# A change to a kernel

A Trainium2 kernel in raw Bass. Each change is traced through the code before it is run; then its result is given, and at the end why.

## The inputs

From the reference program:

~~~python
kernel_name = 'mk_audio_tower_d2_tok_aud1d768_r4_3a85e2'
~~~

The reference program's inputs, by name, type and shape:

~~~text
x: float32 [32, 20000]
L0_tok_mel_filters: float32 [40, 51]
L0_tok_dct: float32 [13, 40]
L0_tok_w_proj: float32 [13, 192]
L0_tok_b_proj: float32 [192]
L0_attn_w_qkv: float32 [192, 2304]
L0_attn_b_qkv: float32 [2304]
L0_attn_reattn_weights: float32 [12, 64, 64]
L0_attn_w_out: float32 [768, 192]
L0_attn_b_out: float32 [192]
L0_ffn_Wqkv: float32 [192, 576]
L0_ffn_Wproj: float32 [192, 192]
L0_ffn_Wrouter: float32 [192, 8]
L0_ffn_W1: float32 [8, 192, 768]
L0_ffn_W2: float32 [8, 768, 192]
L0_ffn_ln1_g: float32 [192]
L0_ffn_ln1_b: float32 [192]
L0_ffn_ln2_g: float32 [192]
L0_ffn_ln2_b: float32 [192]
L1_attn_Wq: float32 [192, 192]
L1_attn_Wk: float32 [192, 192]
L1_attn_Wv: float32 [192, 192]
L1_attn_Wo: float32 [192, 192]
L1_attn_anchor_w: float32 [6, 32, 6]
L1_attn_anchors: float32 [6, 6]
L1_attn_lam: float32 [6]
L1_ffn_moe0_W1: float32 [192, 768]
L1_ffn_moe0_b1: float32 [768]
L1_ffn_moe0_W2: float32 [768, 192]
L1_ffn_moe0_b2: float32 [192]
L1_ffn_A1_W: float32 [5, 192, 768]
L1_ffn_A1_b: float32 [5, 768]
L1_ffn_A2_W: float32 [5, 768, 192]
L1_ffn_A2_b: float32 [5, 192]
L1_ffn_G_W: float32 [6, 192, 2]
L1_ffn_mids: int32 [64]
~~~

## The kernel

This version passes the check below. Parts that the changes do not touch are left out, as marked.

~~~python
from contextlib import ExitStack
import numpy as np
import concourse.bass as bass
from concourse import mybir
F32 = mybir.dt.float32
I32 = mybir.dt.int32
U32 = mybir.dt.uint32
ALU = mybir.AluOpType
ACT = mybir.ActivationFunctionType
AX = mybir.AxisListType
CLIPS, SAMPLES = 32, 20000
FRAME, STEP = 100, 160
# ... lines 13 to 17 left out
NB = 4
GROUPS = CLIPS // NB
# ... lines 20 to 22 left out
E = 8
TOKENS = CLIPS * T
# ... lines 25 to 33 left out
class Attn:
    def __init__(self, index, heads, hd, slot, n, owners):
        self.index, self.heads, self.hd, self.slot, self.n = index, heads, hd, slot, n
        per = 128 // slot
        self.tiles = [min(per, heads - t * per) * slot for t in range(-(-heads // per))]
        self.qk = sum(self.tiles)
        self.inner = heads * hd
# ... lines 41 to 61 left out
        self.before = (0, 0, 0)
    def count(self, fills):
        own = [self.owners[n] for _, n in fills]
        return np.array([len(own), own.count("dve"), own.count("act")])
    def base(self, place, g):
# ... lines 67 to 70 left out
        upto = upto + self.count(o["start"])
        if place == "first":
            return upto, 0 * upto
        upto = upto + self.count(o["first"])
        mid = self.count(o["mid"])
# ... lines 76 to 80 left out
        return upto + self.count(o["last"]), 0 * upto
    def total(self):
        return self.base("tail", 0)[0] + self.count(self.order["tail"])
    def head(self, unit, bank, i):
# ... lines 85 to 88 left out
        return tile * (128 // self.slot) + rg, tile, rg * self.slot
    def osb_view(self, osb, unit):
        n = self.n[unit]
        if self.index == 0:
            v = osb[0:T, 0:768].rearrange("p (i k d) -> p k i d", k=2, d=self.hd)
            return v[:, :, 3 * unit:3 * unit + 3, :]
        v = osb[0:T, 0:4 * self.hd * 3].rearrange("p (i u k d) -> p u k i d", u=2, k=2, d=self.hd)
# ... lines 96 to 98 left out
        self.eng, self.sem, self.base, self.n, self.i, self.per = eng, sem, 0, 0, None, 0
# ... lines 100 to 104 left out
    def after(self, ins):
        ins.then_inc(self.sem, 1)
        self.n += 1
        if self.i is None:
            self.base += 1
            self.eng.wait_ge(self.sem, self.base)
        else:
            self.eng.wait_ge(self.sem, self.base - self.start * self.per + self.i * self.per + self.n)
def wait(eng, sem, count):
    if not isinstance(count, (int, np.integer)) or count > 0:
        eng.wait_ge(sem, int(count) if isinstance(count, np.integer) else count)
def layers():
# ... lines 117 to 121 left out
    out, before = [], np.zeros(3, int)
    for i, (heads, hd, slot, n) in enumerate([(12, 64, 64, [3, 3]), (12, 16, 32, [3, 3]), (6, 32, 32, [2, 1])]):
        a = Attn(i, heads, hd, slot, n, owners[i])
        a.before = before
        before = a.total()
        out.append(a)
    return out
LAYERS = layers()
# ... lines 130 to 132 left out
def constants():
    c = {}
    c["ident"] = np.eye(128)
# ... lines 136 to 155 left out
def build(nc, A, out):
    cols, ncols = const_columns()
    with ExitStack() as ctx:
        def sb(name, shape, dt=F32):
            return ctx.enter_context(nc.sbuf_tensor(name, shape, dt))
        def sem(name):
            return ctx.enter_context(nc.semaphore(name))
        routed = nc.dram_tensor("routed_rows", (E * REGION, D), F32).ap()
        expert_out = nc.dram_tensor("expert_rows", (TILES * 128, D), F32).ap()
        cst = sb("cst", [128, ncols])
        hid = sb("hid", [128, CLIPS, D])
# ... lines 167 to 182 left out
        hot = sb("hot", [128, 2, CLIPS, E])
        gap = sb("gap", [128, CLIPS])
        pos = sb("pos", [128, 2, CLIPS])
        wgt = sb("wgt", [128, 2, CLIPS])
        run = sb("run", [128, E])
# ... lines 188 to 190 left out
        padrow = sb("padrow", [1, E], I32)
# ... lines 192 to 197 left out
        shift = sb("shift", [128, CLIPS])
        ps = ctx.enter_context(nc.psum_tensor("ps", [128, 8, 512], F32))
        def const(name, p=128):
            a, n = cols[name]
            return cst[0:p, a:a + n]
        ident = const("ident")
# ... lines 204 to 206 left out
        QT = region3[:, 0:750].rearrange("p (m t) -> p m t", t=T)
        KT = region3[:, 750:1500].rearrange("p (m t) -> p m t", t=T)
# ... lines 209 to 215 left out
        xres = region3[:, 6800:6800 + CLIPS * D].rearrange("p (b d) -> p b d", b=CLIPS)
        xrow = region3[:, 12944:12944 + NB * D].rearrange("p (b d) -> p b d", b=NB)
        w_l2 = region3[:, 6800:6800 + 1536]
        got = region3[:, 8400:8400 + 8 * D].rearrange("p (s b d) -> p s b d", s=2, b=NB)
        tabf = region3[0:1, 10000:10000 + 3 * (TILES + LOADED) * E].rearrange("p (k x) -> p k x", k=3)
        LW = [
            (w0a, w0b, [wo0[:, j, :] for j in range(6)]),
            (w_l1[:, 0:960], w_l1[0:DB, 960:1920], [w_l1[:, 1920:2112], w_l1[0:DB, 2112:2304]]),
            (w_l2[:, 0:576], w_l2[0:DB, 576:1152], [w_l2[:, 1152:1344], w_l2[0:DB, 1344:1536]]),
# ... lines 225 to 251 left out
        clsa = region3[:, 3800:3800 + NCLS * CLIPS].rearrange("p (i b) -> p i b", i=NCLS)
        clsb = region3[0:DB, 4000:4000 + NCLS * CLIPS].rearrange("p (i b) -> p i b", i=NCLS)
        clsh = region3[0:CLIPS, 4200:4200 + NCLS * D].rearrange("p (i d) -> p i d", i=NCLS)
        clsact = region3[:, 5400:5400 + NEXP * FJ * 96].rearrange("p (e j x) -> p e j x", e=NEXP, j=FJ)
        clso = region3[0:CLIPS, 8300:8300 + 2 * NCLS * D].rearrange("p (i s d) -> p i s d", i=NCLS, s=2)
        gate = region3[0:CLIPS, 10700:10800]
# ... lines 258 to 270 left out
        s_w2 = sem("layer2_weights_loaded")
# ... lines 272 to 292 left out
        s_res = sem("bias_added_to_residual")
# ... lines 294 to 298 left out
        s_exp = sem("probs_ready")
        s_pt = sem("probs_transposed_in_psum")
        s_ptc = sem("probs_transposed_in_sbuf")
        s_o = sem("heads_out_in_psum")
        s_on = sem("heads_out_normalized")
        s_ot = sem("heads_out_transposed_in_psum")
        s_otc = sem("heads_out_transposed_in_sbuf")
        s_y = sem("attention_out_in_psum")
        s_hup = sem("attention_out_taken")
        s_r = sem("routing_matmuls_done")
        s_rt = sem("routing_bank_taken")
        s_hot = sem("one_hots_ready")
# ... lines 311 to 316 stand in the diff
        s_ld = [sem(f"tile_loaded_{k}") for k in range(2)]
        s_mt = sem("tile_transposed_in_psum")
        s_mtc = sem("tile_transposed_in_sbuf")
        s_m1p = sem("expert_hidden_in_psum")
        s_gel = sem("expert_gelu_ready")
        s_gt = sem("expert_gelu_transposed_in_psum")
        s_gtc = sem("expert_gelu_transposed_in_sbuf")
        s_m2p = sem("expert_out_in_psum")
        s_ys = sem("expert_out_in_sbuf")
        s_st = [sem(f"tile_stored_{k}") for k in range(2)]
        s_idy = sem("gather_rows_ready")
        s_got = [sem(f"expert_rows_gathered_{k}") for k in range(2 * NB)]
# ... lines 329 to 350 left out
        def settled(eng, place=0):
# ... lines 352 to 360 left out
        def taken_upto(eng, a, place, g, k, who):
            base, per = a.base(place, g)
            n = int(base[who])
            if k >= 0:
                n += int(a.count(a.order[place][:k + 1])[who])
            elif k == -2:
                n -= int(a.count([(0, clip_fills(a)[-1])])[who])
            wait(eng, (None, s_xd, s_xc)[who], n + (int(per[who]) * g if per[who] else 0))
        def clip_fills(a):
            return [n for _, n in a.order["start"]]
# ... lines 371 to 379 left out
        def took_last(eng, a, place, g, b, name):
# ... lines 381 to 384 left out
            else:
                names = clip_fills(a)
                later = a.count([(0, n) for n in names[names.index(name) + 1:]])
                if name in "xqk":
                    later = later + a.count([(3, "ct")]) * (a.index == 1)
# ... lines 390 to 393 left out
        NORMS = [0, GROUPS, 4 * GROUPS, 5 * GROUPS]
        def norm(a, place, g, which):
            n = NORMS[a.index]
            if a.index != 1:
                return n + (1 if place == "start" else g + 2)
            if place == "start":
                return n + dict(own=1, next=2)[which]
            if place == "first":
                return n + dict(own=3, next=4)[which]
            if place == "mid":
                return n + 3 * g + dict(own=2, route=3, next=4)[which]
            return n + 3 * (GROUPS - 1) + (2 if place == "last" else 3)
        def norm_of(a, place, g):
            if place == "start" or place == "first":
                return norm(a, "start", 0, "next")
            if a.index != 1:
                return NORMS[a.index] + g + 1
            return NORMS[1] + 3 * g + 1
        def routed_group(place, g):
            return GROUPS - 1 if place == "tail" else g - 1
        def vview(a):
            return Vr[0:T, 0:a.heads * (a.hd + 1)].rearrange("p (h x) -> p h x", h=a.heads)
# ... lines 416 to 424 left out
        def heads_out(a, s):
            n = a.n[s % 2]
            return ps[0:T, 6, 0:2 * n * (a.hd + 1)].rearrange("p (k i x) -> p k i x", k=2, i=n)
# ... lines 428 to 436 left out
        def _(sp):
            sp.dma_start(cst[:, :], A["consts"]).then_inc(s_const, 16)
            sp.dma_start(melw, A["melw"]).then_inc(s_tokw, 16)
            sp.dma_start(dct, A["dct"]).then_inc(s_tokw, 16)
            sp.dma_start(wproj, A["wproj"]).then_inc(s_tokw, 16)
            sp.dma_start(dft, A["dft"]).then_inc(s_tokw, 16)
            sp.dma_start(frames, A["frames"]).then_inc(s_frames, 16)
            sp.dma_start(rows[:, :], A["rows"].partition_broadcast(128)).then_inc(s_cols, 16)
            sp.dma_start(colsm[:, 0:42], A["cols"]).then_inc(s_cols, 16)
            sp.dma_start(region1[:, 0:384], A["reat"]).then_inc(s_reat, 16)
            sp.dma_start(region1[:, 384:384 + 28], A["anchor"]).then_inc(s_anc, 16)
            sp.dma_start(w0a, A["w0a"]).then_inc(s_w0, 16)
            sp.dma_start(w0b, A["w0b"]).then_inc(s_w0, 16)
            sp.dma_start(region2[:, 4608:5760], A["wo0"]).then_inc(s_w0, 16)
            sp.dma_start(w_l1[:, :], A["w1"]).then_inc(s_w1, 16)
            sp.wait_ge(s_set, 1)
            sp.dma_start(m1a, A["m1a"]).then_inc(s_m1, 16)
# ... lines 454 to 469 stand in the diff
            load_tile(0, 0)
            load_tile(1, 1)
# ... lines 472 to 477 stand in the diff
                    load_tile(2 * i + par + LOADED, par)
                    sp.wait_ge(s_ys, 2 * i + par + 1)
                    sp.dma_start(expert_out[bass.ds((2 * i + par) * 128, 128), :],
                                 ys[:, par, :]).then_inc(s_st[par], 16)
            for par in range(2):
                sp.wait_ge(s_ld[par], 16 * (TILES + LOADED) // 2)
            sp.wait_ge(s_m2p, TILES)
            sp.dma_start(region1[:, 0:7680], A["a1"]).then_inc(s_f1, 16)
            sp.dma_start(region1[:, 7680:7680 + 2 * FF + FJ * D], A["f"]).then_inc(s_f1, 16)
            sp.dma_start(a2, A["a2"]).then_inc(s_f2, 16)
            sp.dma_start(rows2, A["rows2"].partition_broadcast(128)).then_inc(s_f2, 16)
            sp.wait_ge(s_hup, 3 * CLIPS)
            sp.dma_start(region3[:, 10800:10880], A["lastcols"]).then_inc(s_f2, 16)
# ... lines 491 to 502 left out
        def mixture_tensor(pe, mm):
            pe.wait_ge(s_m1, 32)
            pe.wait_ge(s_m2, 16)
            pe.wait_ge(s_tab, 1)
            def turn_rows(par, i):
                pe.wait_ge(s_ld[par], 16 * (i + 1))
                nc.tensor.transpose(ps[:, 0, 0:128], xs[:, par, 0:DA], ident)
                nc.tensor.transpose(ps[0:DB, 0, 128:256], xs[:, par, DA:D], ident).then_inc(s_mt, 1)
            def expert_of(t):
                return pe.value_load(tab[0:1, 1, bass.ds(t, 1)], min_val=0, max_val=E - 1)
            def hidden(par, half, e):
                o = ps[:, 1 + 2 * par + half, 0:384]
                mm(o, xsT[:, par, 0:128], m1a[:, bass.ds(e * FF + half * 384, 384)], True, False)
                last = mm(o, xsT[0:DB, par, 128:256], m1b[:, bass.ds(e * FF + half * 384, 384)], False, True)
                if half:
                    last.then_inc(s_m1p, 1)
            def tile(i, par):
# ... lines 520 to 527 left out
                for j in range(FJ):
                    last = nc.tensor.transpose(ps[:, 5 + j // 3, (j % 3) * 128:(j % 3 + 1) * 128],
                                               act1[:, par, j * 128:(j + 1) * 128], ident)
# ... lines 531 to 535 left out
                for j in range(FJ):
                    last = mm(ps[:, 7, 0:D], act1T[:, par, j * 128:(j + 1) * 128],
                              m2[:, bass.ds(e * (FJ * D) + j * D, D)], j == 0, j == FJ - 1)
                last.then_inc(s_m2p, 1)
            turn_rows(0, 0)
            pe.wait_ge(s_mtc, 1)
            turn_rows(1, 0)
            e = expert_of(0)
            hidden(0, 0, e)
            hidden(0, 1, e)
            tile(0, 0)
            tile(0, 1)
            with pe.Fori(1, TILES // 2) as i:
                tile(i, 0)
                tile(i, 1)
        @block.tensor
# ... lines 552 to 557 stand in the diff
            pe.wait_ge(s_set, 1)
            mm(ps[:, 6, 0:6], const("pair"), column(HSC, 6)).then_inc(s_hsum, 1)
            pe.wait_ge(s_set, 2)
            pe.wait_ge(s_frames, 16)
            with pe.Fori(0, GROUPS) as g:
                mm(ps[0:2 * BINS, 0, 0:GT], dft, frames[:, bass.ds(g * GT, GT)]).then_inc(s_dft, 1)
                pe.wait_ge(s_pow, g + 1)
                mm(ps[0:MELS, 1, 0:GT], melw, power).then_inc(s_mel, 1)
                pe.wait_ge(s_log, g + 1)
                pe.wait_ge(s_hid, g)
                for b in range(NB):
                    last = mm(ps[0:T, 2 + b // 2, (b % 2) * D:(b % 2 + 1) * D],
                              logmel[:, b * T:(b + 1) * T], combined)
                last.then_inc(s_tok, 1)
            def project(a, place, g, b, name):
                bank = fill(a, place, b, name)[1]
                wa, wb, _ = LW[a.index]
# ... lines 575 to 579 left out
                if name == "x":
                    later, at = (0, 0) if place == "start" else following(b)
                    pe.wait_ge(s_xn, norm(a, place, g, "next") if later else norm_of(a, place, g))
                    nc.tensor.transpose(ps[0:DA, bank, 0:T], xn[0:T, at, 0:DA], ident[0:T, 0:T])
                    last = nc.tensor.transpose(ps[0:DB, bank, 128:128 + T], xn[0:T, at, DA:D], ident[0:T, 0:T])
                elif name[0] in "qk":
                    took(pe, a, place, g, b, "x")
                    for j, tile in enumerate(tiles_of(a, name)):
# ... lines 588 to 590 left out
                        mm(o, wa[:, c:c + w], xa, True, False)
                        last = mm(o, wb[:, c:c + w], xb, False, True)
                elif name[0] == "v":
# ... lines 594 to 596 left out
                    mm(o, xa, wa[:, c:c + w], True, False)
                    last = mm(o, xb, wb[:, c:c + w], False, True)
                elif name in ("ra", "rb"):
                    if name == "ra":
                        pe.wait_ge(s_xn, norm(a, place, g, "route"))
                    c, w = (0, DA) if name == "ra" else (DA, DB)
                    for i in range(NB):
                        last = nc.tensor.transpose(ps[0:w, bank, i * T:(i + 1) * T],
                                                   xrow[0:T, i, c:c + w], ident[0:T, 0:T])
                elif name == "lg":
                    took(pe, a, place, g, 2, "ra")
                    took(pe, a, place, g, 2, "rb")
                    for i in range(NB):
                        o = ps[0:T, bank, i * E:(i + 1) * E]
                        mm(o, rTa[:, i * T:(i + 1) * T], column(ROUT_A, E), True, False)
                        last = mm(o, rTb[:, i * T:(i + 1) * T], column(ROUT_B, E, DB), False, True)
                else:
                    pe.wait_ge(s_hot, routed_group(place, g) + 1)
                    picked = route[0:T, 0:NB * E]
                    mm(ps[0:T, bank, 0:NB * E], const("before", T)[:, 0:T], picked)
                    last = mm(ps[0:T, bank, NB * E:2 * NB * E], const("ones", T)[:, 0:T], picked)
                last.then_inc(s_x, 1)
            def scores(a, place, g, s):
                step = (a.index * GROUPS + g) * UNITS
                b = s // 2
                for kind in "qk":
                    name = kind + str(s % 2) if a.halves == 2 else kind
                    if place == "start":
                        took(pe, a, place, g, 0, name)
                    elif a.halves == 2 or s % 2 == 0:
                        took_last(pe, a, place, g, b, name)
                wait(pe, s_sub, step + s)
                for i in range(a.n[s % 2]):
# ... lines 630 to 636 stand in the diff
                clip = (a.index * GROUPS + g) * NB
                def probs_transposed(s):
                    pe.wait_ge(s_exp, step + s + 1)
                    wait(pe, s_ptc, step + s)
                    if s % 2 == 0:
                        wait(pe, s_otc, clip + b)
                    for k in range(2):
                        for i in range(a.n[s % 2]):
                            last = nc.tensor.transpose(ps[0:T, 4 + k, i * T:(i + 1) * T],
                                                       probs(a, s)[:, k, i, :], ident[0:T, 0:T])
                    last.then_inc(s_pt, 1)
                def heads(s):
                    pe.wait_ge(s_ptc, step + s + 1)
# ... lines 650 to 654 left out
                    for k in range(2):
                        for i in range(a.n[s % 2]):
                            h, _, _ = a.head(s % 2, k, i)
                            last = mm(heads_out(a, s)[:, k, i, :], probsT(a, s)[:, k, i * T:(i + 1) * T],
                                      vview(a)[:, h, :])
                    last.then_inc(s_o, 1)
                def projections(slot):
                    for name in a.slots[slot] if more else []:
# ... lines 663 to 682 left out
                projections(3)
                pe.wait_ge(s_on, step + s + 2)
                for j, (c, w) in enumerate(out_runs(a)):
                    last = nc.tensor.transpose(ps[0:w, 4 + j // 3, (j % 3) * T:(j % 3 + 1) * T],
                                               osb[0:T, c:c + w], ident[0:T, 0:T])
                last.then_inc(s_ot, 1)
                projections(4)
                if routing and b == 2:
                    project(a, place, g, b, "lg")
                pe.wait_ge(s_otc, clip + b + 1)
                wait(pe, s_hup, clip + b)
                for j, (c, w) in enumerate(out_runs(a)):
# ... lines 695 to 701 stand in the diff
                if a.index == 2:
                    mixture_tensor(pe, mm)
# ... lines 704 to 709 stand in the diff
                for b in range(NB):
                    clip_body(a, "first", 0, b, True)
                with pe.Fori(1, GROUPS - 1) as g:
                    for b in range(NB):
                        clip_body(a, "mid", g, b, True)
                for b in range(NB):
                    clip_body(a, "last", GROUPS - 1, b, b < NB - 1)
                for b, name in a.order["tail"]:
                    project(a, "tail", GROUPS - 1, b, name)
            pe.wait_ge(s_f1, 32)
            pe.wait_ge(s_f2, 48)
            pe.wait_ge(s_hup, 3 * CLIPS)
            def turned(g):
                pe.wait_ge(s_xn, NORMS[3] + g + 1)
                for k, c, w in ((0, 0, DA), (1, DA, DB)):
                    for b in range(NB):
                        last = nc.tensor.transpose(ps[0:w, 4 + k, b * T:(b + 1) * T],
                                                   xn[0:T, b, c:c + w], ident[0:T, 0:T])
                last.then_inc(s_lx, 1)
            def last_group(g, more):
                pe.wait_ge(s_lxd, g + 1)
                for j in range(FJ):
                    wait(pe, s_fg, g * FJ + j - 1)
                    mm(ps[:, j % 2, 0:GT], f1a[:, j * 128:(j + 1) * 128], xTa[:, :], True, False)
                    mm(ps[:, j % 2, 0:GT], f1b[:, j * 128:(j + 1) * 128], xTb[:, :], False, True).then_inc(s_fh, 1)
# ... lines 735 to 737 left out
                for b in range(NB):
                    wait(pe, s_ft, g * NB + b - 1)
                    for j in range(FJ):
                        last = mm(ps[0:T, 6 + b % 2, 0:D], actF[:, j, b * T:(b + 1) * T],
# ... lines 742 to 749 left out
            for i in range(NCLS):
                mm(ps[0:CLIPS, 4, 2 * i:2 * i + 2], clsa[:, i, :], gwa[:, 2 * i:2 * i + 2], True, False)
                last = mm(ps[0:CLIPS, 4, 2 * i:2 * i + 2], clsb[:, i, :], gwb[:, 2 * i:2 * i + 2], False, True)
            last.then_inc(s_cgate, 1)
            for e in range(NEXP):
# ... lines 755 to 758 left out
                for j in range(FJ):
                    o = ps[:, 2 * (e % 2) + j // 3, (j % 3) * 96:(j % 3) * 96 + n * CLIPS]
                    stop = first + step * (n - 1) + 1
                    c = e * FF + j * 128
                    mm(o, a1a[:, c:c + 128], clsa[:, first:stop:step, :], True, False)
                    last = mm(o, a1b[:, c:c + 128], clsb[:, first:stop:step, :], False, True)
                last.then_inc(s_ch, 1)
            pe.wait_ge(s_cg, NEXP)
            pe.wait_ge(s_ft, CLIPS)
            for i in range(NCLS):
                if i >= 2:
                    pe.wait_ge(s_ct, i - 1)
                for s in range(2):
                    e, f = PAIR[i][s], PAIR[i][1 - s]
                    at = SERVES[e].index(i) * CLIPS
                    for j in range(FJ):
                        c = (f * FJ + j) * D
                        last = mm(ps[0:CLIPS, 6 + i % 2, s * D:(s + 1) * D], clsact[:, e, j, at:at + CLIPS],
# ... lines 777 to 779 left out
        def _(act):
# ... lines 781 to 787 left out
            def evict(a, place, g, b, name):
# ... lines 789 to 795 left out
                elif name[0] in "qk":
                    dst = QT if name[0] == "q" else KT
# ... lines 798 to 800 left out
                    else:
                        for j, tile in enumerate(tiles):
                            w = a.tiles[tile]
                            src = ps[0:w, bank, j * T:(j + 1) * T]
                            if a.index == 0:
                                last = nc.scalar.activation(QT[:, tile, :], src, ACT.Identity,
# ... lines 807 to 809 left out
                else:
                    src = ps[0:T, bank, 0:a.inner].rearrange("p (h x) -> p h x", h=a.heads)
                    last = nc.scalar.copy(vview(a)[:, :, 0:a.hd], src)
                last.then_inc(s_xc, 1)
            def exp(a, g, s):
# ... lines 815 to 817 left out
                nc.scalar.activation(p, p, ACT.Exp,
                                     scale=1.0 if a.index == 2 else float(a.hd) ** -0.5).then_inc(s_exp, 1)
            def clip_body(a, place, g, b, more):
                step = (a.index * GROUPS + g) * UNITS
                clip = (a.index * GROUPS + g) * NB
                def evictions(slot):
                    for name in a.slots[slot] if more else []:
# ... lines 825 to 844 left out
                else:
                    for j, (_, w) in enumerate(out_runs(a)):
# ... lines 847 to 856 left out
            for a in LAYERS:
                if a.index == 0:
                    act.wait_ge(s_cols, 32)
                if a.index == 2:
                    act.wait_ge(s_tab, 1)
# ... lines 862 to 883 left out
            for e in range(NEXP):
                act.wait_ge(s_ch, e + 1)
                n = len(SERVES[e]) * CLIPS
# ... lines 887 to 894 left out
        def _(dve):
# ... lines 896 to 916 left out
            V.tensor_copy(run[:, :], const("region"))
# ... lines 918 to 924 left out
            def measure(count, src):
                wait(dve, s_xn, count - 1)
                settled(nc.vector)
                for b in range(NB):
                    last = V.bn_stats(stats[0:T, b, :], src(b))
                ch.after(last)
                settled(nc.vector)
                for b in range(NB):
                    last = V.bn_aggr(mv[0:T, b, :], stats[0:T, b, :])
                last.then_inc(s_var, 1)
            def apply(count, src, dst):
                dve.wait_ge(s_rstd, count)
                for b in range(NB):
                    last = V.tensor_scalar(dst(b), src(b), mv[0:T, b, 0:1], rstd[0:T, b:b + 1],
                                           ALU.subtract, ALU.mult)
                last.then_inc(s_xn, 1)
            def hid_of(g):
                return lambda b: hid[0:T, g * NB + b, :]
            def xres_of(g):
                return lambda b: xres[0:T, g * NB + b, :]
            def xn_of(b):
                return xn[0:T, b, :]
            def evict(a, place, g, b, name):
# ... lines 948 to 965 left out
                elif name == "ct":
                    V.tensor_copy(table(5)[:, 0:E], run[0:T, :])
                    last = V.tensor_copy(route[0:T, 9 * NB * E:11 * NB * E], ps[0:T, bank, 0:2 * NB * E])
                elif name[0] == "k":
                    tiles = tiles_of(a, name)
                    if a.index == 0:
                        n, t0 = len(tiles), tiles[0]
                        last = V.tensor_tensor(KT[:, t0:t0 + n, :],
                                               ps[:, bank, 0:n * T].rearrange("p (m t) -> p m t", m=n),
                                               column(BK + t0, n).unsqueeze(2).to_broadcast([128, n, T]), ALU.add)
                    else:
                        for j, tile in enumerate(tiles):
                            w = a.tiles[tile]
                            last = V.tensor_scalar(KT[0:w, tile, :], ps[0:w, bank, j * T:(j + 1) * T],
                                                   float(a.hd) ** -0.5, column(ANC + tile, 1, w),
                                                   ALU.mult, ALU.add)
                else:
                    n = a.heads // a.halves
                    half, w = int(name[1]), n * a.hd
                    src = ps[0:T, bank, 0:w].rearrange("p (h x) -> p h x", h=n)
                    dst = vview(a)[:, half * n:(half + 1) * n, 0:a.hd]
# ... lines 987 to 1000 left out
            def clip_body(a, place, g, b, more):
# ... lines 1002 to 1004 left out
                ahead = place != "last"
                routing = a.index == 1 and place != "first"
                def evictions(slot):
                    for name in a.slots[slot] if more else []:
                        evict(a, place, g, b, name)
                def heads_normalized(s):
                    n = a.n[s % 2]
                    dve.wait_ge(s_o, step + s + 1)
                    o = heads_out(a, s)
                    r = rsum[0:T, s % 2, 0:2 * n].rearrange("p (k i) -> p k i", k=2)
                    wait(dve, s_on, step + s - 1)
                    ch.after(V.reciprocal(r, o[:, :, :, a.hd]))
                    wait(dve, s_ot, clip + b)
                    V.tensor_tensor(a.osb_view(osb, s % 2), o[:, :, :, 0:a.hd],
                                    r.unsqueeze(3).to_broadcast([T, 2, n, a.hd]), ALU.mult).then_inc(s_on, 1)
                if routing and b == 3:
                    evict(a, place, g, 2, "lg")
                if more:
# ... lines 1023 to 1036 stand in the diff
                        measure(norm(a, place, g, "route"), xres_of(routed_group(place, g)))
                    if b == 3:
                        took(dve, a, place, g, 2, "lg")
# ... lines 1040 to 1053 stand in the diff
                heads_normalized(s + 1)
                if more:
                    less_max(a, g, s + 2)
                evictions(3)
                evictions(4)
                dve.wait_ge(s_y, clip + b + 1)
                if a.index == 0:
                    dve.wait_ge(s_res, g + 1)
                dst = xres[0:T, g * NB + b, :] if a.index == 1 else hid[0:T, g * NB + b, :]
                V.tensor_tensor(dst, ps[0:T, 7, 0:D], dst, ALU.add).then_inc(s_hup, 1)
# ... lines 1064 to 1069 stand in the diff
                if routing and b == 1:
                    for k in range(2 * NB):
                        wait(dve, s_scat[k], 16 * routed_group(place, g))
                    apply(norm(a, place, g, "route"), xres_of(routed_group(place, g)), xrow_of)
                if routing and b == 3:
                    evict(a, place, g, 3, "ct")
                    took(dve, a, place, g, 3, "ct")
                    rows_found(routed_group(place, g))
            def xrow_of(b):
                return xrow[0:T, b, :]
            def table(k, n=NB * E):
                return route[0:T, k * NB * E:k * NB * E + n]
            def per_expert(x):
# ... lines 1083 to 1105 left out
            def rows_found(g):
                before, totals, base = table(9), per_expert(table(10)), per_expert(table(5))
                for b in range(1, NB):
                    ch.after(V.tensor_tensor(base[:, b, :], base[:, b - 1, :], totals[:, b - 1, :], ALU.add))
                ch.after(V.tensor_tensor(run[0:T, :], base[:, NB - 1, :], totals[:, NB - 1, :], ALU.add))
                ch.after(V.tensor_tensor(table(6), table(5), before, ALU.add))
                for k, h in ((0, first), (1, other)):
                    ch.after(V.tensor_tensor(table(2), table(6), h, ALU.mult))
                    ch.after(V.tensor_reduce(number, per_expert(table(2)), AX.X, ALU.add))
                    V.tensor_copy(pos[0:T, k, bass.ds(g * NB, NB)], number)
                    last = V.tensor_copy(idx[0:T, k, :], number)
                    if k == 0:
                        ch.after(last)
                last.then_inc(s_idx, 1)
            def tables():
# ... lines 1121 to 1127 stand in the diff
                ch.after(V.tensor_reduce(tiles, sp8, AX.X, ALU.add))
                ch.after(V.tensor_copy(end, tiles))
                for e in range(1, E):
                    ch.after(V.tensor_tensor(end[:, e:e + 1], end[:, e:e + 1], end[:, e - 1:e], ALU.add))
                ch.after(V.tensor_tensor(adjust, end, tiles, ALU.subtract))
                start = tiles
                ch.after(V.tensor_copy(start, adjust))
                ch.after(V.scalar_tensor_tensor(adjust, adjust, 128.0, const("region", T), ALU.mult, ALU.subtract))
                n = TILES + LOADED
                shape = [1, n, E]
                def grid(x):
                    return x.rearrange("p (t e) -> p t e", t=n)
                t_ = grid(const("tile", 1))
# ... lines 1141 to 1151 left out
                V.tensor_copy(tab[0:1, 1, :], work2[:, :, 0]).then_inc(s_tab, 1)
                for k in range(2):
                    big = spread[P, :].rearrange("p (b e) -> p b e", b=CLIPS)
                    ch.after(V.tensor_tensor(big, hot[P, k, :, :],
                                             adjust.unsqueeze(1).to_broadcast([T, CLIPS, E]), ALU.mult))
# ... lines 1157 to 1185 left out
            def gather_rows(g):
                V.tensor_copy(idy[0:T, :, :], pos[0:T, :, bass.ds(g * NB, NB)]).then_inc(s_idy, 1)
            def mix(g):
                for k in range(2):
                    for b in range(NB):
                        dve.wait_ge(s_got[k * NB + b], 16 * (g + 1))
                        h = hid[0:T, g * NB + b, :]
                        last = V.scalar_tensor_tensor(h, got[0:T, k, b, :], wgt[0:T, k, bass.ds(g * NB + b, 1)],
                                                      h, ALU.mult, ALU.add)
                    if k == 0:
                        ch.after(last)
                ch.after(last)
            for a in LAYERS:
                if a.index == 2:
                    tables()
                    mixture()
                    dve.wait_ge(s_m2p, TILES)
                    dve.wait_ge(s_res, 2 * GROUPS)
                dve.wait_ge(s_hid, GROUPS)
                if a.index:
# ... lines 1206 to 1218 stand in the diff
                    measure(n, hid_of(0))
                    apply(n, hid_of(0), xn_of)
                for name in clip_fills(a):
                    evict(a, "start", 0, 0, name)
                less_max(a, 0, 0)
                for b in range(NB):
                    clip_body(a, "first", 0, b, True)
                with dve.Fori(1, GROUPS - 1) as g:
                    ch.enter(g, CHAIN[a.index], 1)
                    for b in range(NB):
                        clip_body(a, "mid", g, b, True)
                    ch.leave(GROUPS - 2)
                for b in range(NB):
                    clip_body(a, "last", GROUPS - 1, b, b < NB - 1)
                if a.index == 1:
                    g = GROUPS - 1
                    dve.wait_ge(s_hup, (GROUPS + g + 1) * NB)
                    measure(norm(a, "tail", g, "route"), xres_of(g))
                    for k in range(2 * NB):
                        dve.wait_ge(s_scat[k], 16 * g)
                    apply(norm(a, "tail", g, "route"), xres_of(g), xrow_of)
                    evict(a, "tail", g, 2, "ra")
                    evict(a, "tail", g, 2, "lg")
                    took(dve, a, "tail", g, 2, "lg")
                    one_hots(g)
# ... lines 1244 to 1249 stand in the diff
                dve.wait_ge(s_lx, g + 1)
                V.tensor_copy(xTa[:, :], ps[:, 4, 0:GT])
                ch.after(V.tensor_copy(xTb[:, :], ps[0:DB, 5, 0:GT]))
                V.tensor_copy(clsa[:, :, bass.ds(g * NB, NB)],
                              xTa[:, :].rearrange("p (b t) -> p t b", t=T)[:, 0:NCLS, :]).then_inc(s_lxd, 1)
                V.tensor_copy(clsb[:, :, bass.ds(g * NB, NB)],
                              xTb[:, :].rearrange("p (b t) -> p t b", t=T)[:, 0:NCLS, :]).then_inc(s_cls, 1)
            def last_group(g, more):
                if more:
                    n = NORMS[3] + g + 2
                    measure(n, hid_of(g + 1))
                    dve.wait_ge(s_lx, g + 1)
                    apply(n, hid_of(g + 1), xn_of)
                    rows_turned(g + 1)
                dve.wait_ge(s_res, 2 * GROUPS + g + 1)
                for b in range(NB):
# ... lines 1266 to 1273 stand in the diff
                ch.enter(g, CHAIN[3], 1)
                last_group(g, True)
                ch.leave(GROUPS - 2)
            last_group(GROUPS - 1, False)
            def pairs(c):
                return gate[:, c:c + 12].rearrange("p (i s) -> p i s", s=2)
            def wide(x):
                return x.unsqueeze(2).to_broadcast([CLIPS, NCLS, 2])
            dve.wait_ge(s_cgate, 1)
            logits = ps[0:CLIPS, 4, 0:12].rearrange("p (i s) -> p i s", s=2)
            top, total, least = gate[:, 32:38], gate[:, 40:46], gate[:, 48:54]
            ch.after(V.tensor_reduce(top, logits, AX.X, ALU.max))
            V.tensor_tensor(pairs(0), logits, wide(top), ALU.subtract).then_inc(s_csub, 1)
# ... lines 1287 to 1298 left out
            for i in range(NCLS):
                dve.wait_ge(s_cy, i + 1)
                for s in range(2):
                    c = (1 + PAIR[i][1 - s]) * D
                    last = V.tensor_tensor(clso[:, i, s, :], ps[0:CLIPS, 6 + i % 2, s * D:(s + 1) * D],
                                           rows2[0:CLIPS, c:c + D], ALU.add)
# ... lines 1305 to 1314 left out
        def _(pool):
# ... lines 1316 to 1321 left out
            def deviations(count):
                pool.wait_ge(s_var, count)
                ch.after(G.tensor_tensor(rstd[0:T, :], mv[0:T, :, 1], const("eps", T), ALU.add))
                G.tensor_tensor(rstd[0:T, :], rstd[0:T, :], const("half", T), ALU.pow).then_inc(s_rstd, 1)
            def gather(g):
                pool.wait_ge(s_idy, g + 1)
                settled(nc.gpsimd, 0)
                for k in range(2):
                    for b in range(NB):
# ... lines 1331 to 1333 left out
                        ).then_inc(s_got[k * NB + b], 16)
            def add_rows(g, x):
                four = hid[0:T, bass.ds(g * NB, NB), :]
                G.tensor_tensor(four, four, x, ALU.add).then_inc(s_res, 1)
            def with_bias(g, count):
                pool.wait_ge(s_xn, count)
                settled(nc.gpsimd, 1)
                add_rows(g, rows[0:T, D:2 * D].unsqueeze(1).to_broadcast([T, NB, D]))
            def scatter(g):
                pool.wait_ge(s_idx, g + 1)
                settled(nc.gpsimd, 2)
                for k in range(2):
                    for b in range(NB):
                        G.indirect_dma_start(
                            out=routed, in_=xrow[0:T, b, :], in_offset=None,
                            out_offset=bass.IndirectOffsetOnAxis(ap=idx[0:T, k, b:b + 1], axis=0),
                        ).then_inc(s_scat[k * NB + b], 16)
            def group_body(a, place, g):
                if a.index == 0:
                    if place != "last":
# ... lines 1354 to 1359 stand in the diff
                    if place != "first":
                        h = routed_group(place, g)
                        deviations(norm(a, place, g, "route"))
                    if place in ("first", "mid"):
                        deviations(norm(a, place, g, "next"))
                    if place != "first":
                        add_rows(h, xres[0:T, bass.ds(h * NB, NB), :])
                        scatter(h)
# ... lines 1368 to 1382 stand in the diff
                with pool.Fori(1, GROUPS - 1) as g:
                    ch.enter(g, CHAIN_POOL[a.index], 1)
                    group_body(a, "mid", g)
                    ch.leave(GROUPS - 2)
                group_body(a, "last", GROUPS - 1)
                if a.index == 1:
                    group_body(a, "tail", GROUPS - 1)
            pool.wait_ge(s_f2, 48)
            def last_rows(g):
                wait(pool, s_out, 16 * g)
# ... lines 1393 to 1399 stand in the diff
                deviations(NORMS[3] + g + 1)
                last_rows(g)
                ch.leave(GROUPS - 1)
    return nc
def fold(w):
    n = w.shape[1]
    out = np.zeros((128, 2 * n), np.float32)
    out[:, :n] = w[:DA]
    out[:DB, n:] = w[DA:]
    return out
def slots(w, heads, hd, slot):
    if hd == slot:
        return w
    out = np.zeros((w.shape[0], heads, slot), np.float32)
    out[:, :, :hd] = w.reshape(-1, heads, hd)
    return out.reshape(w.shape[0], heads * slot)
def lay_out(x):
# ... lines 1417 to 1419 left out
    clips = f["x"][:, :STEP * T].reshape(CLIPS, T, STEP)[:, :, :FRAME]
# ... lines 1421 to 1449 left out
    d["w2"] = np.concatenate([fold(w), fold(f["L1_attn_Wo"].T)], 1)
# ... lines 1451 to 1466 left out
def kernel(**inputs):
# ... lines 1468 to 1474 left out
    out = nc.dram_tensor("out", (CLIPS, T, D), F32, kind="ExternalOutput").ap()
# ... lines 1476 to 1478 left out
~~~

## The check

Each version is built for the chip and then run in the instruction-level simulator with its race detector on. The run must end, and the outputs must be finite and agree with the reference within bounds. A version can fail by a data race, a semaphore race, a deadlock, NaN or inf, wrong values, a read of memory that it has not written, or a refusal by the build. The simulator fills memory that was never written with NaN and refuses most reads of bytes that still belong to an earlier tile. The race detector takes semaphore waits and drains, with what follows from them, as order. Queue order serves between TensorE's matmuls and transposes, except in the row-tile case below; on another engine it does not order a compute instruction's write after an earlier compute instruction's read, whatever the distance. It also counts as data races, when nothing orders them, two engines on one PSUM bank and 32-partition quadrant, reads included; two matmuls from different row tiles of one tiling mode into one bank and quadrant; and two Pool instructions in which different Q7 cores both read or both write the same 16 partitions, the cores being counted from each operand's start partition. A wait on an engine's compute instruction covers its earlier compute instructions. Most reads of SBUF or PSUM bytes last written under another tensor's name are refused, padding included.

## Change 1, to the kernel above

~~~diff
--- before.py
+++ after.py
@@ -311,6 +311,7 @@
         s_idx = sem("scatter_rows_ready")
         s_scat = [sem(f"rows_scattered_{k}") for k in range(2 * NB)]
         s_tab = sem("tile_tables_ready")
+        s_padrow = sem("pad_rows_known")
         s_pad = sem("pad_rows_written")
         s_gexp = sem("gap_exponential_ready")
         s_wgt = sem("mixture_weights_ready")
@@ -454,16 +455,15 @@
             sp.dma_start(m1b, A["m1b"]).then_inc(s_m1, 16)
             sp.wait_ge(s_hup, CLIPS)
             sp.dma_start(m2, A["m2"]).then_inc(s_m2, 16)
-            sp.wait_ge(s_res, 2 * GROUPS)
-            for k in range(2 * NB):
-                sp.wait_ge(s_scat[k], 16 * GROUPS)
-            sp.dma_start(w_l2, A["w2"]).then_inc(s_w2, 16)
-            sp.wait_ge(s_tab, 1)
+            sp.wait_ge(s_padrow, 1)
             sp.wait_ge(s_setp, 1)
             for e in range(E):
                 r = sp.value_load(padrow[0:1, e:e + 1], min_val=0, max_val=E * REGION - 128)
                 sp.dma_start(routed[bass.ds(r, 128), :], zeros[:, :]).then_inc(s_pad, 16)
             sp.wait_ge(s_pad, 16 * E)
+            sp.wait_ge(s_tab, 1)
+            for k in range(2 * NB):
+                sp.wait_ge(s_scat[k], 16 * GROUPS)
             def load_tile(t, par):
                 r = sp.value_load(tab[0:1, 0, bass.ds(t, 1)], min_val=0, max_val=E * REGION - 128)
                 sp.dma_start(xs[:, par, :], routed[bass.ds(r, 128), :]).then_inc(s_ld[par], 16)
@@ -472,6 +472,8 @@
             for par in range(2):
                 sp.wait_ge(s_mt, par + 1)
                 load_tile(AHEAD + par, par)
+            sp.wait_ge(s_res, 2 * GROUPS)
+            sp.dma_start(w_l2, A["w2"]).then_inc(s_w2, 16)
             with sp.Fori(0, TILES // 2) as i:
                 for par in range(2):
                     sp.wait_ge(s_mt, 2 * i + par + AHEAD + 1)
@@ -552,6 +554,9 @@
         def _(pe):
             def mm(o, lhsT, rhs, first=True, last=True):
                 return nc.tensor.matmul(o, lhsT, rhs, start=first, stop=last)
+            def keep_warm(n):
+                for _ in range(n):
+                    mm(ps[:, 7, 0:512], ident, cst[:, 0:512])
             pe.wait_ge(s_const, 16)
             pe.wait_ge(s_tokw, 64)
             mm(ps[0:MELS, 7, 0:D], dct, wproj).then_inc(s_comb, 1)
@@ -630,7 +635,7 @@
                     for k in range(2):
                         _, tile, p = a.head(s % 2, k, i)
                         last = mm(ps[0:T, k, i * T:(i + 1) * T],
-                                  QT[p:p + a.hd, tile, :], KT[p:p + a.hd, tile, :])
+                                  QT[p:p + a.slot, tile, :], KT[p:p + a.slot, tile, :])
                 last.then_inc(s_s, 1)
             def clip_body(a, place, g, b, more):
                 step = (a.index * GROUPS + g) * UNITS
@@ -695,7 +700,6 @@
                     last = mm(ps[0:T, 7, 0:D], OT[0:w, j, :], LW[a.index][2][j], j == 0, c + w == a.inner)
                 last.then_inc(s_y, 1)
             for a, loaded, n in ((LAYERS[0], s_w0, 48), (LAYERS[1], s_w1, 16), (LAYERS[2], s_w2, 16)):
-                pe.wait_ge(loaded, n)
                 if a.index == 0:
                     pe.wait_ge(s_set, 3)
                     pe.wait_ge(s_hid, GROUPS)
@@ -704,6 +708,9 @@
                     pe.wait_ge(s_gel, TILES)
                     pe.wait_ge(s_gtc, TILES)
                     pe.wait_ge(s_ys, TILES)
+                    pe.wait_ge(s_got[2 * NB - 1], 16)
+                    keep_warm(5)
+                pe.wait_ge(loaded, n)
                 for name in clip_fills(a):
                     project(a, "start", 0, 0, name)
                 scores(a, "start", 0, 0)
@@ -1023,14 +1030,14 @@
                     evict(a, place, g, b, "x")
                 less_max(a, g, s + 1)
                 evictions(0)
-                if ahead:
-                    if a.index == 0 and b == 2:
-                        apply(norm(a, place, g, "next"), hid_of(g + 1), xn_of)
-                    if a.index == 1 and b == 2:
-                        n = norm(a, place, g, "next")
-                        measure(n, xres_of(g + 1))
-                    if a.index == 2 and b == 0:
-                        gather_rows(g + 1)
+                if a.index == 0 and ahead and b == 2:
+                    apply(norm(a, place, g, "next"), hid_of(g + 1), xn_of)
+                if a.index == 1 and ahead and b == 2:
+                    measure(norm(a, place, g, "next"), xres_of(g + 1))
+                if a.index == 0 and not ahead and b == 2:
+                    measure(norm(LAYERS[1], "start", 0, "next"), xres_of(0))
+                if a.index == 2 and ahead and b == 0:
+                    gather_rows(g + 1)
                 if routing:
                     if b == 1:
                         dve.wait_ge(s_hup, (GROUPS + routed_group(place, g) + 1) * NB)
@@ -1040,14 +1047,22 @@
                         one_hots(routed_group(place, g))
                 heads_normalized(s)
                 evictions(1)
-                if ahead:
-                    if a.index == 0 and b == 1:
-                        measure(norm(a, place, g, "next"), hid_of(g + 1))
-                    if a.index == 1 and b == 0:
-                        measure(norm(a, place, g, "own"), hid_of(g + 1))
-                    if a.index and b == 2:
-                        n = norm(a, place, g, "next")
-                        apply(n, xres_of(g + 1) if a.index == 1 else hid_of(g + 1), xn_of)
+                if a.index == 0 and ahead and b == 1:
+                    measure(norm(a, place, g, "next"), hid_of(g + 1))
+                if a.index == 1 and ahead and b == 0:
+                    measure(norm(a, place, g, "own"), hid_of(g + 1))
+                if a.index == 0 and not ahead and b == 0:
+                    dve.wait_ge(s_hup, NB)
+                    measure(norm(LAYERS[1], "start", 0, "own"), hid_of(0))
+                if b == 2:
+                    if a.index == 1 and ahead:
+                        apply(norm(a, place, g, "next"), xres_of(g + 1), xn_of)
+                    if a.index == 2 and ahead:
+                        apply(norm(a, place, g, "next"), hid_of(g + 1), xn_of)
+                    if a.index == 0 and not ahead:
+                        apply(norm(LAYERS[1], "start", 0, "next"), xres_of(0), xn_of)
+                    if a.index == 2 and not ahead:
+                        apply(NORMS[3] + 1, hid_of(0), xn_of)
                 evictions(2)
                 if routing and b == 2:
                     evict(a, place, g, b, "ra")
@@ -1064,6 +1079,11 @@
                 if a.index == 1 and ahead and b == 0:
                     n = norm(a, place, g, "own")
                     apply(n, hid_of(g + 1), xres_of(g + 1))
+                if a.index == 0 and not ahead and b == 0:
+                    apply(norm(LAYERS[1], "start", 0, "own"), hid_of(0), xres_of(0))
+                if a.index == 2 and not ahead and b == 1:
+                    dve.wait_ge(s_hup, 2 * CLIPS + NB)
+                    measure(NORMS[3] + 1, hid_of(0))
                 if a.index == 2 and ahead and b == 1:
                     mix(g + 1)
                     measure(norm(a, place, g, "next"), hid_of(g + 1))
@@ -1121,7 +1141,6 @@
                 P = slice(0, T)
                 count, tiles, end, adjust = (tl[P, k, :] for k in range(4))
                 ch.after(V.tensor_tensor(count, run[P, :], const("region", T), ALU.subtract))
-                ch.after(V.tensor_copy(padrow[0:1, :], run[0:1, :]))
                 sp8 = spread[P, :].rearrange("p (e k) -> p e k", e=E)
                 ch.after(V.tensor_tensor(sp8, count.unsqueeze(2).to_broadcast([T, E, 32]),
                                          const("bounds", T).rearrange("p (e k) -> p e k", e=E), ALU.is_gt))
@@ -1206,13 +1225,7 @@
                     dve.wait_ge(s_hup, a.index * CLIPS)
                 V.memset(vview(a)[:, :, a.hd:a.hd + 1], 1.0)
                 n = norm(a, "start", 0, "next")
-                if a.index == 1:
-                    own = norm(a, "start", 0, "own")
-                    measure(own, hid_of(0))
-                    apply(own, hid_of(0), xres_of(0))
-                    measure(n, xres_of(0))
-                    apply(n, xres_of(0), xn_of)
-                else:
+                if a.index != 1:
                     if a.index == 2:
                         gather_rows(0)
                         mix(0)
@@ -1244,6 +1257,7 @@
                     evict(a, "tail", g, 3, "ct")
                     took(dve, a, "tail", g, 3, "ct")
                     rows_found(g)
+                    V.tensor_copy(padrow[0:1, :], run[0:1, :]).then_inc(s_padrow, 1)
             dve.wait_ge(s_hup, 3 * CLIPS)
             dve.wait_ge(s_f2, 48)
             def rows_turned(g):
@@ -1266,8 +1280,6 @@
                     dve.wait_ge(s_fy, g * NB + b + 1)
                     V.tensor_tensor(fin[0:T, b, :], ps[0:T, 6 + b % 2, 0:D],
                                     fin[0:T, b, :], ALU.add).then_inc(s_ft, 1)
-            measure(NORMS[3] + 1, hid_of(0))
-            apply(NORMS[3] + 1, hid_of(0), xn_of)
             rows_turned(0)
             last_group(0, True)
             with dve.Fori(1, GROUPS - 1) as g:
@@ -1354,6 +1366,9 @@
                         count = norm(a, place, g, "next")
                         deviations(count)
                         with_bias(g + 1, count)
+                    else:
+                        deviations(norm(LAYERS[1], "start", 0, "own"))
+                        deviations(norm(LAYERS[1], "start", 0, "next"))
                 elif a.index == 1:
                     if place in ("first", "mid"):
                         deviations(norm(a, place, g, "own"))
@@ -1368,15 +1383,16 @@
                 elif place != "last":
                     gather(g + 1)
                     deviations(norm(a, place, g, "next"))
+                else:
+                    deviations(NORMS[3] + 1)
             for a in LAYERS:
                 if a.index == 2:
                     for k in range(2):
                         pool.wait_ge(s_st[k], 16 * (TILES // 2))
                     gather(0)
-                if a.index == 1:
-                    deviations(norm(a, "start", 0, "own"))
                 count = norm(a, "start", 0, "next")
-                deviations(count)
+                if a.index != 1:
+                    deviations(count)
                 if a.index == 0:
                     with_bias(0, count)
                 group_body(a, "first", 0)
@@ -1393,7 +1409,6 @@
                 settled(nc.gpsimd, 3)
                 G.tensor_tensor(fin[0:T, :, :], hid[0:T, bass.ds(g * NB, NB), :],
                                 rows2[0:T, 0:D].unsqueeze(1).to_broadcast([T, NB, D]), ALU.add).then_inc(s_res, 1)
-            deviations(NORMS[3] + 1)
             last_rows(0)
             with pool.Fori(1, GROUPS) as g:
                 ch.enter(g, CHAIN_POOL[3], 1)
~~~

### Trace

1. Hunks in order.
- New semaphore `s_padrow`.
- SP: pad writes wait on `s_padrow`. The `s_scat` and `s_tab` waits move behind the pads, and the `w_l2` load moves behind the first tile loads.
- PE: `keep_warm` writes bank 7.
- `scores` takes `a.slot` rows of QT and KT.
- `wait_ge(loaded, n)` moves. A wait on `s_got[7]` and `keep_warm(5)` come before layer 2.
- DVE: layer 1's first two norms (9 and 10) move into layer 0's last group, writing `xres_of(0)` and `xn`. Norm 41 moves into layer 2's last group.
- The `padrow` copy moves from `tables` to the layer 1 tail.
- Pool: the matching `deviations` calls move.

2. Norm counts. `NORMS` is 0, 8, 32, 40 with GROUPS = 8. Layer 0 gives 1 at the start, 2 in first, 3 to 8 in mid (`g+2`, g = 1..6). Layer 1's own is 8+1 = 9 and next is 10. In layer 0's last group, `measure(9)` waits `s_xn` >= 8, already reached by group 6's apply. `apply(9)` follows b=0's `s_hup`, `measure(10)` waits 9 at b=2, and `apply(10)` follows `evictions(1)`. Layer 1 first then starts with own = 8+3 = 11. The sequence is unbroken.

3. Does Pool supply these in the same order? Its layer 0 last body issues `deviations(9)` then `deviations(10)`, the start call is skipped by `if a.index != 1`, and layer 1 first asks for 11. Its earlier work, `with_bias(7, 8)` in mid g=6, waits only for `s_xn` 8. No cycle. The write of `rstd` for 10 waits `s_var` 10, which follows DVE's wait for `s_xn` 9, so the old readers of `mv` and `rstd` are done.

4. Is `hid_of(0)` final when norm 9 measures it? `dve.wait_ge(s_hup, NB)` covers clips 0 to 3 of group 0, and each of those adds followed `s_res` >= 1, so Pool's bias is in. Layer 0 group 7 writes only clips 28 to 31. This closes.

5. Could the early `xres_of(0)` write hit live data? It covers region3 columns 6800 to 7568. QT and KT take 0 to 1500. The layer 0 output weight is in region2. Layer 1 keeps `xres` live beside the shared QT, KT, Vr and xn views. Views at lines 209 to 215 and `probs` are left out, so a layer 0 buffer there cannot be excluded from print. Tokenizer inputs finished before DVE's wait `s_hid` >= GROUPS. Nothing printed collides.

6. `xn` in the last groups: is PE still reading the old clip 3? PE transposes `x` of the following clip, `at` = 3 during b=2, with `more` true as b < 3. DVE's clip body places the `x` eviction before `evictions(0)`, and the new applies sit after `evictions(1)`, where layers 1 and 2 put theirs in mid. The eviction follows the PE transposes, so the write is ordered. After it, b=3 has `more` false and projects nothing.

7. Norm 41. Layer 2 counts 33, 34 and so on up to 40 at mid g=6. `measure(41)` in last b=1 waits `s_xn` 40 and `s_hup` 64+4, so group 0 is final. Pool's new `else` supplies 41 before `pool.wait_ge(s_f2, 48)`. PE's `turned(0)` waits 41. The apply needs no `rows2`. The final loops keep their own `ch` counts, since the moved `ch.after` calls lie outside all Fori bodies.

8. `padrow`. `rows_found(7)` writes `run` under `ch.after`, which waits at once, and later chain waits follow. The copy then reads settled values and carries `s_padrow`. SP's `value_load` waits for 1. The F32 to I32 copy is of a kind that existed before, on VectorE. No other writer of `padrow` or `s_padrow` is printed.

9. Pads beside scatters: do they hit the same DRAM rows? Pads write `routed[run[e] : run[e]+128]`. The last scatters use `base + before`, an exclusive count, so their rows stay below the final `run[e]`. Pads used to run after all scatters, and a pad reaching into the next expert's region would have erased live rows, so regions are wide enough. Would the detector take a scatter as the whole tensor? Eight scatters of one group, on separate semaphores with no wait between them, already write `routed`, so row addresses must tell them apart. The Trainium skill says DMAs on one engine are not ordered and only the completion semaphore is. Disjoint rows need no order. `load_tile` still follows `s_pad` 128, `s_tab` and all eight `s_scat` at 128.

10. `w_l2` covers 6800 to 8336, groups 0 to 2 of `xres`. The load still waits `s_res` 16, all Pool reads, and SP has also passed `s_scat`. `got` begins at 8400 and `tabf` at 10000. SP stands before its loop until `s_res` 16, which comes from Pool before the mixture, so no cycle. PE waits `s_w2` 16 after the mixture, and the DMA is issued before the Fori, so it is reachable.

11. `keep_warm`: output 128 x 512 fp32 is 2048 bytes, one full bank 7. The last reader was the DVE or ACT copy into `ys`, covered by `s_ys` >= TILES. `cst` is loaded whole under `s_const`; ident 128, bounds 256 and before/ones 128 each together exceed 512 columns. All five matmuls set start, and TensorE writes land in issue order per the Trainium skill's PSUM page. The next bank 7 user starts fresh.

12. `s_got[7]` >= 16 on PE: `gather(0)` needs `s_st` and `s_idy` 1, where DVE's `gather_rows(0)` waits for nothing PE does after the mixture. Could `gather(1)` meet the wait as well? It needs `s_idy` 2 from DVE's first clip, which needs PE's layer 2 projections, issued after the wait. Ordered.

13. Scores: only layer 1 changes, 16 to 32 rows. Are rows 16 to 31 written? `w_l1` has 960 = 384+384+192 columns, so q and k are projected at slot width. `slots` pads with zeros, so the products' padding is zero. The layer 1 q and k evictions and the use of that padding are left out. K = 32 at p = 0, 32, 64, 96 keeps the same row group.

14. Weighing: no fault follows from the printed lines. The riskiest new access is the pad DMA concurrent with the last scatters, closed by `run` being an exclusive end of scattered rows; next come the early `xres` write and the padded score rows, which rest partly on unseen lines. The forecast is a pass.

Verdict before the run: it passes the check (chance of passing: 80 in 100).

### Result

The version passed the check.

## Why change 1 passed

A near version deadlocked:

~~~text
DeadlockException: Deadlock detected!
simulate(): machine quiescent with 18 timeline(s) still parked — deadlock:
  core 0 I-225: parked on SemWait { wait: SyncWait { sync_type: semaphore, id: 162, ant_name: Some("tile_transposed_in_psum"), wait_mode: sem_ge_imm, wait_value: Some(1), wait_reg: None }, receive_overhead_ns: 0 }
  core 0 I-2955: parked on SemWait { wait: SyncWait { sync_type: semaphore, id: 106, ant_name: Some("layer2_weights_loaded"), wait_mode: sem_ge_imm, wait_value: Some(16), wait_reg: None }, receive_overhead_ns: 12 }
[cut]
~~~

From that version to this one:

~~~diff
--- before.py
+++ after.py
@@ -701,5 +701,4 @@
                 last.then_inc(s_y, 1)
             for a, loaded, n in ((LAYERS[0], s_w0, 48), (LAYERS[1], s_w1, 16), (LAYERS[2], s_w2, 16)):
-                pe.wait_ge(loaded, n)
                 if a.index == 0:
                     pe.wait_ge(s_set, 3)
@@ -712,4 +711,5 @@
                     pe.wait_ge(s_got[2 * NB - 1], 16)
                     keep_warm(5)
+                pe.wait_ge(loaded, n)
                 for name in clip_fills(a):
                     project(a, "start", 0, 0, name)
~~~

The easiest place to break was the order of the layer 2 weight load against the mixture. SP now issues `sp.dma_start(w_l2, A["w2"]).then_inc(s_w2, 16)` after `sp.wait_ge(s_mt, par + 1)` for par 0 and 1. Those counts come from PE's `turn_rows(0, 0)` and `turn_rows(1, 0)` inside `mixture_tensor`. So PE must not ask for `s_w2` before the mixture. Here `pe.wait_ge(loaded, n)` stands after `mixture_tensor(pe, mm)` and `keep_warm(5)`.

The near version kept that wait at the top of the layer loop. PE then waited for `s_w2` 16 while SP waited for `s_mt` 1, and each increment lay behind the other's wait. The message shows both ends: I-225 on `tile_transposed_in_psum` >= 1, likely SP's, and I-2955 on `layer2_weights_loaded` >= 16, likely PE's.

In the kernel before change 1, SP issued `w_l2` before any tile load, so the early wait was harmless. The rule comes from the code: an engine's wait must not precede, in its own stream, an increment that the awaited work needs. The other wait just before the load, `s_res` 16, stood before it in the earlier kernel too; it comes from Pool's 8 layer 0 and 8 layer 1 adds, the last in the tail. A chip run of either version is not run.

The trace in hindsight. The forecast was right. Step 10 decided it by placing PE's `s_w2` wait "after the mixture", but it checked only `s_res` on SP's side. It left out `s_mt` 1 and 2; the first is the wait that the near version's message names.

Step 10 is false in "groups 0 to 2 of `xres`". One group is 4 x 192 = 768 columns, so 6800 to 8336 covers two groups, 0 and 1. The wait on `s_res` 16 covers both.

Steps 5, 9 and 13 rested on left-out lines: the other region3 views, the size of the routed regions with the `before` table, and the layer 1 q and k evictions with their padding. The pass shows no fault from these in the check; it settles nothing about the chip.

To carry over. When a DMA is moved behind waits on another engine's progress, list every such wait and check that the other engine reaches those increments before it waits for the DMA.
